# Rebalancing the early phase: the first exchange of the edge-key sort, and the split of node statistics between the Vector and Scalar engines

A Trainium2 kernel in Tile, reviewed for correctness before it was run.

## The reference

~~~python
import numpy as np
import jax
import jax.numpy as jnp
def _softmax(x, axis=-1):
    return jax.nn.softmax(x, axis=axis)
def _gelu(x):
    return jax.nn.gelu(x, approximate=True)
def _silu(x):
    return jax.nn.silu(x)
def _sigmoid(x):
    return jax.nn.sigmoid(x)
def _layernorm(x, axis=-1, eps=1e-05):
    m = jnp.mean(x, axis=axis, keepdims=True)
    v = jnp.var(x, axis=axis, keepdims=True)
    return (x - m) / jnp.sqrt(v + eps)
def _scatter_add(tgt, idx, src, axis=0):
    return tgt.at[idx].add(src)
def _segment_sum(src, seg, n):
    return jax.ops.segment_sum(src, seg, n)
kernel_name = 'mk_gnn_ffn_d1_gnn_r8_89cf0d'
def setup_inputs(seed: int=0):
    np.random.seed(seed)
    _w = jnp.asarray
    def _rec_inputs():
        import jax
        import jax.numpy as jnp
        _gk = jax.random.key(seed)
        x = -0.0003713 + 1 * jax.random.normal(jax.random.fold_in(_gk, 1), (6250, 256), jnp.float32)
        src = jax.random.randint(jax.random.fold_in(_gk, 2), (100000,), 0, 6250, jnp.int32)
        dst = jnp.minimum((6250 * jax.random.uniform(jax.random.fold_in(_gk, 3), (100000,)) ** 2.0).astype(jnp.int32), 49999)
        _o = jnp.argsort(dst, stable=True)
        src = src[_o]
        dst = dst[_o]
        return (x, src, dst)
    x, src, dst = _rec_inputs()
    def _L0_gnn_setup():
        import jax, jax.numpy as jnp
        import numpy as np
        N_NODES = 6250
        IN_DIM = 256
        OUT_DIM = 128
        NUM_HEADS = 2
        N_EDGES = 100000
        def _gat_forward(x, edge_index, W_w, W_b, a):
            N = x.shape[0]
            H, D = (NUM_HEADS, OUT_DIM)
            Wh = (x @ W_w + W_b).reshape(N, H, D)
            src, dst = (edge_index[0], edge_index[1])
            a_src, a_dst = (a[:D], a[D:])
            s = jnp.einsum('nhd,d->nh', Wh, a_src)
            t = jnp.einsum('nhd,d->nh', Wh, a_dst)
            e = jax.nn.leaky_relu(s[src] + t[dst], negative_slope=0.2)
            m = jax.ops.segment_max(e, src, num_segments=N)
            ex = jnp.exp(e - m[src])
            denom = jax.ops.segment_sum(ex, src, num_segments=N)
            alpha = ex / denom[src]
            agg = jax.ops.segment_sum(alpha[:, :, None] * Wh[dst], src, num_segments=N)
            deg = jax.ops.segment_sum(jnp.ones_like(src, dtype=Wh.dtype), src, num_segments=N)
            h_prime = jnp.where(deg[:, None, None] > 0, agg, Wh)
            return h_prime.reshape(N, H * D)
        key = jax.random.key(seed)
        k1, k2, k3, k4, k5 = jax.random.split(key, 5)
        x = jax.random.normal(k1, (N_NODES, IN_DIM), dtype=jnp.float32)
        edge_index = jax.random.randint(k2, (2, N_EDGES), 0, N_NODES, dtype=jnp.int64)
        fan = IN_DIM + OUT_DIM * NUM_HEADS
        W_w = jax.random.uniform(k3, (IN_DIM, OUT_DIM * NUM_HEADS), dtype=jnp.float32, minval=-np.sqrt(6.0 / fan), maxval=np.sqrt(6.0 / fan))
        W_b = jnp.zeros((OUT_DIM * NUM_HEADS,), dtype=jnp.float32)
        fa = 1 + 2 * OUT_DIM
        a = jax.random.uniform(k4, (2 * OUT_DIM,), dtype=jnp.float32, minval=-np.sqrt(6.0 / fa), maxval=np.sqrt(6.0 / fa))
        return {'x': x, 'edge_index': edge_index, 'W_w': W_w, 'W_b': W_b, 'a': a}
    _L0_gnn_all = _L0_gnn_setup()
    _L0_gnn_in = {k: v for k, v in _L0_gnn_all.items() if k in ('W_w', 'W_b', 'a')}
    del _L0_gnn_all
    def _L0_ffn_setup():
        import jax, jax.numpy as jnp
        import numpy as np
        C = 256
        HID = 1024
        E = 8
        TEMP = 1.0
        key = jax.random.key(seed)
        ks = jax.random.split(key, 7)
        x = jax.random.normal(ks[0], (8, 2048, C), dtype=jnp.float32)
        W1 = jax.random.normal(ks[1], (C, HID), dtype=jnp.float32) * 0.02
        b1 = jnp.zeros((HID,), dtype=jnp.float32)
        Wg = jax.random.normal(ks[2], (HID, E), dtype=jnp.float32) * 0.02
        bg = jnp.zeros((E,), dtype=jnp.float32)
        Wd = jax.random.normal(ks[3], (E, HID, C), dtype=jnp.float32) * 0.02
        bd = jnp.zeros((E, C), dtype=jnp.float32)
        return {'x': x, 'W1': W1, 'b1': b1, 'Wg': Wg, 'bg': bg, 'Wd': Wd, 'bd': bd}
    _L0_ffn_all = _L0_ffn_setup()
    _L0_ffn_in = {k: v for k, v in _L0_ffn_all.items() if k in ('W1', 'b1', 'Wg', 'bg', 'Wd', 'bd')}
    del _L0_ffn_all
    return {'x': x, 'src': src, 'dst': dst, 'L0_gnn_W_w': _L0_gnn_in['W_w'], 'L0_gnn_W_b': _L0_gnn_in['W_b'], 'L0_gnn_a': _L0_gnn_in['a'], 'L0_ffn_W1': _L0_ffn_in['W1'], 'L0_ffn_b1': _L0_ffn_in['b1'], 'L0_ffn_Wg': _L0_ffn_in['Wg'], 'L0_ffn_bg': _L0_ffn_in['bg'], 'L0_ffn_Wd': _L0_ffn_in['Wd'], 'L0_ffn_bd': _L0_ffn_in['bd']}
def reference(x, src, dst, L0_gnn_W_w, L0_gnn_W_b, L0_gnn_a, L0_ffn_W1, L0_ffn_b1, L0_ffn_Wg, L0_ffn_bg, L0_ffn_Wd, L0_ffn_bd):
    import jax
    import jax.numpy as jnp
    def _L0_gnn_ref(x, edge_index, W_w, W_b, a):
        import jax, jax.numpy as jnp
        import numpy as np
        N_NODES = 6250
        IN_DIM = 256
        OUT_DIM = 128
        NUM_HEADS = 2
        N_EDGES = 100000
        def _gat_forward(x, edge_index, W_w, W_b, a):
            N = x.shape[0]
            H, D = (NUM_HEADS, OUT_DIM)
            Wh = (x @ W_w + W_b).reshape(N, H, D)
            src, dst = (edge_index[0], edge_index[1])
            a_src, a_dst = (a[:D], a[D:])
            s = jnp.einsum('nhd,d->nh', Wh, a_src)
            t = jnp.einsum('nhd,d->nh', Wh, a_dst)
            e = jax.nn.leaky_relu(s[src] + t[dst], negative_slope=0.2)
            m = jax.ops.segment_max(e, src, num_segments=N)
            ex = jnp.exp(e - m[src])
            denom = jax.ops.segment_sum(ex, src, num_segments=N)
            alpha = ex / denom[src]
            agg = jax.ops.segment_sum(alpha[:, :, None] * Wh[dst], src, num_segments=N)
            deg = jax.ops.segment_sum(jnp.ones_like(src, dtype=Wh.dtype), src, num_segments=N)
            h_prime = jnp.where(deg[:, None, None] > 0, agg, Wh)
            return h_prime.reshape(N, H * D)
        return _gat_forward(x, edge_index, W_w, W_b, a)
    def _L0_ffn_ref(x, W1, b1, Wg, bg, Wd, bd):
        import jax, jax.numpy as jnp
        import numpy as np
        C = 256
        HID = 1024
        E = 8
        TEMP = 1.0
        orig_shape = x.shape
        xf = x.reshape(-1, orig_shape[-1])
        H = jax.nn.gelu(xf @ W1 + b1, approximate=False)
        probs = jax.nn.softmax((H @ Wg + bg) / TEMP, axis=-1)
        assign = jnp.argmax(probs, axis=-1)
        out = jnp.zeros_like(xf)
        for e in range(Wd.shape[0]):
            y = H @ Wd[e] + bd[e]
            sel = (assign == e)[:, None]
            out = out + jnp.where(sel, probs[:, e:e + 1] * y, 0.0)
        return out.reshape(orig_shape)
    edge_index = jnp.stack([src, dst])
    x = x + _L0_gnn_ref(_layernorm(x, axis=-1), edge_index, L0_gnn_W_w, L0_gnn_W_b, L0_gnn_a)
    x = x + _L0_ffn_ref(_layernorm(x, axis=-1)[None], L0_ffn_W1, L0_ffn_b1, L0_ffn_Wg, L0_ffn_bg, L0_ffn_Wd, L0_ffn_bd)[0]
    return x
~~~

## The kernel before

This version passed the check below.

Parts that the change does not touch are left out, as marked.

~~~python
import struct
from contextlib import ExitStack
import concourse.bass as bass
import concourse.tile as tile
from concourse import mybir
from concourse.bass import ds
from concourse.masks import make_identity
from concourse._compat import with_exitstack
F32 = mybir.dt.float32
BF16 = mybir.dt.bfloat16
I32 = mybir.dt.int32
U16 = mybir.dt.uint16
AF = mybir.ActivationFunctionType
ALU = mybir.AluOpType
AX = mybir.AxisListType
PSUM = bass.MemoryType.PSUM
DRAM = bass.MemoryType.DRAM
DVE = mybir.EngineType.DVE
PE = mybir.EngineType.PE
SP = mybir.EngineType.SP
P = 128
def of_bits(bits):
    return struct.unpack("<f", struct.pack("<I", bits))[0]
BIG = 1.0e30
TINY = 1.0e-30
# ... lines 26 to 43 left out
):
    nc = tc.nc
    N, C = x.shape
    E = src.shape[0]
    HC = W.shape[1]
    D = a.shape[0] // 2
    H = HC // D
    HID = W1.shape[1]
    NX = Wg.shape[1]
    KC = C // P
    KH = HID // P
    EPS = 1e-5
    SLOPE = 0.2
    NB = -(-N // P)
    E0 = E // P
    ES = -(-E // (16 * P)) * 16
    KQ = -(-ES // P)
    KR = ES // KQ
    assert KR * KQ == ES
    HB, HK = 2, 4
    HOT = HB * P
    ND, NC, WIN = 12, 3, HK + 40
    NR = WIN - HK - ND
    KS = ES + WIN
    NS = NC * P
    T = ND + NC
    QS = [0, 5, 10, T]
    HT = 5
    D2 = D + H
    TW = H * D2
    SE = D2 + D
    FB = 4
    NPH = -(-(NB - 1) // FB) + 1
    G = P // 4
    RW = C + 4
    RD = HID + C + 2
    CAP = (-(-N // P) + 1) * P
    SPARE = NX * CAP
    NMAX = 2 * NX
    TILES = (N + NX * (P - 1)) // P - 1
    LAG = NX * P // 2
    SPREAD = 60.0
    NWIN = -(-P * KS // WIN)
    PAIRS = NB // 2
    const = ctx.enter_context(tc.tile_pool(name="const", bufs=1))
    dram = ctx.enter_context(tc.tile_pool(name="scratch", bufs=1, space=DRAM))
    dram4 = ctx.enter_context(tc.tile_pool(name="scratch4", bufs=4, space=DRAM))
    table = dram.tile([N, TW], F32, name="table")
    keys = dram.tile([NWIN, WIN], I32, name="keys")
    waiting = dram.tile([PAIRS, P, 2, C], F32, name="waiting")
    terms = dram.tile([NB * 2 * H, P], F32, name="terms")
    empty = dram.tile([P, RD], F32, name="empty")
    by_expert = dram.tile([SPARE + P, RD], F32, name="by_expert")
    ident = const.tile([P, P], F32, name="ident")
    make_identity(nc, ident)
    iota_s = const.tile([P, NS], F32, name="iota_s")
# ... lines 100 to 102 left out
    iota_p = const.tile([P, 1], F32, name="iota_p")
    nc.gpsimd.iota(iota_p, pattern=[[0, 1]], base=0, channel_multiplier=1,
                   allow_small_or_imprecise_dtypes=True)
    slot_of = const.tile([P, NC], F32, name="slot_of")
    nc.gpsimd.iota(slot_of, pattern=[[P, NC]], base=0, channel_multiplier=1,
                   allow_small_or_imprecise_dtypes=True)
    ones = const.tile([P, 1], F32, name="ones")
    nc.vector.memset(ones, 1.0)
    token = const.tile([P, NB], F32, name="token")
    nc.gpsimd.iota(token, pattern=[[P, NB]], base=0, channel_multiplier=1,
                   allow_small_or_imprecise_dtypes=True)
    before_bf = const.tile([P, P], BF16, name="before_bf")
    nc.vector.tensor_scalar(before_bf, iota_r, iota_p, None, op0=ALU.is_gt)
    upto_bf = const.tile([P, P], BF16, name="upto_bf")
    nc.vector.tensor_scalar(upto_bf, iota_r, iota_p, None, op0=ALU.is_ge)
    iota_p128 = const.tile([P, 1], F32, name="iota_p128")
    nc.vector.tensor_scalar(iota_p128, iota_p, float(P), None, op0=ALU.add)
    ones_bf = const.tile([P, P], BF16, name="ones_bf")
    nc.gpsimd.memset(ones_bf, 1.0)
    bd3 = const.tile([3, NX * C], BF16, name="bd3")
    first_f = const.tile([P, NB + 1], F32, name="first_f")
    nc.gpsimd.iota(first_f[:, 0:1], pattern=[[0, 1]], base=0, channel_multiplier=KS,
                   allow_small_or_imprecise_dtypes=True)
    first = const.tile([P, NB + 1], I32, name="first")
    iota_bf = const.tile([P, HOT], BF16, name="iota_bf")
    nc.vector.tensor_copy(iota_bf, iota_s[:, :HOT])
    hot_x = const.tile([P, HB, TW], F32, name="hot_x")
    hot_e = const.tile([P, HB, 2, H], F32, name="hot_e")
    cnt = const.tile([P, NB], F32, name="cnt")
    late = const.tile([P, NB, 3], F32, name="late")
    den_all = const.tile([P, NB, H], F32, name="den_all")
    nc.gpsimd.memset(den_all, 1.0)
    bad = const.tile([P, 4], F32, name="bad")
    bias = const.tile([P, C], F32, name="bias")
    src_term = const.tile([P, NB, 2 * H, 3], BF16, name="src_term")
    def rows_of(b):
        return min(P, N - b * P)
    def rsqrt(pool, o, var, name):
        n = list(var.shape)
        ve = pool.tile(n, F32, name=name + "ve")
        nc.vector.tensor_scalar(ve, var, EPS, None, op0=ALU.add)
        gi = pool.tile(n, I32, name=name + "gi")
# ... lines 145 to 147 left out
        sq = pool.tile(n, F32, name=name + "sq")
# ... lines 149 to 152 left out
    def thirds(o, v, pool, name):
        piece = pool.tile([3, v.shape[-1]], BF16, name=name, bufs=1)
# ... lines 155 to 162 left out
    with ExitStack() as edges:
# ... lines 164 to 167 left out
        kp = edges.enter_context(tc.tile_pool(name="keyp", bufs=2))
        gp = edges.enter_context(tc.tile_pool(name="gath", bufs=4))
        ep = edges.enter_context(tc.tile_pool(name="edge", bufs=2))
        fc = edges.enter_context(tc.tile_pool(name="ffnc", bufs=1))
        fw = edges.enter_context(tc.tile_pool(name="ffnw", bufs=2))
        pfix = edges.enter_context(tc.tile_pool(name="pfix", bufs=1, space=PSUM))
        ps2 = edges.enter_context(tc.tile_pool(name="eps2", bufs=2, space=PSUM))
        pff = edges.enter_context(tc.tile_pool(name="pff", bufs=3, space=PSUM))
        fix = pfix.tile([P, 512], F32, name="fix")
# ... lines 177 to 179 left out
        sp = pre.enter_context(tc.tile_pool(name="sort", bufs=1))
        wp = pre.enter_context(tc.tile_pool(name="projw", bufs=3))
        gpool = pre.enter_context(tc.tile_pool(name="projg", bufs=3))
        def early(t, fn, *args):
            at((t - TG) / TS, 0, fn, *args)
        TG, TS = 106.0, 2.0
        def load_edges(name, v, fill):
            t = sp.tile([KR, KQ, P], I32, name=name)
# ... lines 188 to 197 left out
        w_sb = sp.tile([P, KC, TW], F32, name="w_sb")
# ... lines 199 to 201 left out
        a_bc = sp.tile([P, 2 * D], F32, name="a_bc")
        nc.scalar.dma_start(out=a_bc, in_=a.partition_broadcast(P))
        nc.scalar.dma_start(out=bias, in_=Wb.partition_broadcast(P))
        keya = sp.tile([P, KQ * P], F32, name="keya")
        keyb = sp.tile([P, ES], F32, name="keyb")
        flat = keys.rearrange("n w -> (n w)")
        filler = sp.tile([P, KS - ES], I32, name="filler")
        nc.gpsimd.memset(filler, 0x47E0007F)
        blank = sp.tile([P, RD // 2], F32, name="blank")
        nc.gpsimd.memset(blank, 0.0)
        nc.gpsimd.memset(blank[:, RD // 2 - 1:], float(N))
        ones_sq = sp.tile([P, P], F32, name="ones_sq")
        nc.gpsimd.memset(ones_sq, 1.0)
        mean_of = sp.tile([P, P], F32, name="mean_of")
# ... lines 216 to 223 left out
        def deal_keys():
            for q0 in range(0, KQ, 4):
                n = min(4, KQ - q0)
                pk = ps2.tile([P, 512], F32, name="pm")
# ... lines 228 to 230 left out
                dealt.append((pk, q0 * KR, n * KR))
        def exchange_dealt(o):
            for pk, c0, n in dealt:
                v = pk[:, :n].rearrange("p (n s) -> p n s", s=2)
# ... lines 235 to 278 left out
        def first_window():
            few = sp.tile([P, HK], F32, name="few")
            n = sp.tile([P, 1], F32, name="few_n")
# ... lines 282 to 285 left out
        sq = sp.tile([P, KC, H], F32, name="sq")
        tops = sp.tile([P, H], F32, name="tops")
        top = sp.tile([P, 1], F32, name="top")
        low = sp.tile([P, 2], F32, name="low")
        z_bias = sp.tile([P, 2, H], F32, name="z_bias")
        junk2 = sp.tile([P, D], F32, name="junk2")
        def center():
            p_m = ps2.tile([P, 512], F32, name="pm")[:, :HC].rearrange("p (h c) -> p h c", h=H)
# ... lines 294 to 297 left out
                nc.vector.tensor_sub(w[k], w[k], p_m)
        def columns(k):
            for h in range(H):
                v = bias[:, h * D:(h + 1) * D] if k == KC else w_sb[:, k, h * D2:h * D2 + D]
                for j, av in ((0, a_bc[:, D:]), (1, a_bc[:, :D])):
                    o = z_bias[:, j, h:h + 1] if k == KC else w_sb[:, k, (D, SE)[j] + h:(D, SE)[j] + h + 1]
                    nc.vector.scalar_tensor_tensor(junk2, v, 1.0, av, op0=ALU.mult, op1=ALU.mult, accum_out=o)
        def bound():
            nc.vector.tensor_mul(sq, w_sb[:, :, D:D2], w_sb[:, :, D:D2])
            p_sq = ps2.tile([P, 512], F32, name="pm")
            for k in range(KC):
                nc.tensor.matmul(p_sq[:, :H], ones_sq, sq[:, k, :], start=(k == 0), stop=(k == KC - 1))
            nc.scalar.activation(tops, p_sq[:, :H], AF.Sqrt, scale=1.001 * C)
        def bias_terms():
            nc.vector.tensor_reduce(top, tops, AX.X, ALU.max)
            nc.vector.tensor_scalar(low[:, 0:1], top, -1.0, None, op0=ALU.mult)
            nc.vector.tensor_scalar(low[:, 1:2], top, -SLOPE, None, op0=ALU.mult)
            nc.vector.tensor_add(z_bias[:, 0], z_bias[:, 0], z_bias[:, 1])
            nc.vector.tensor_scalar(z_bias[:, 0], z_bias[:, 0], top, None, op0=ALU.add)
            nc.vector.tensor_scalar(bad[:, 2:3], top, SPREAD / 2, None, op0=ALU.is_gt)
        CH, ACT_ST, SHARED = 4, 16, 12
        z_all = sp.tile([P, NB, H], F32, name="z_all")
        mv = sp.tile([P, NB, 2], F32, name="mv")
        rs = sp.tile([P, NB], F32, name="rs")
        node = {}
        def load_x(name, b0):
            n = min(NB, b0 + CH) - b0
            xg = node[name, b0] = gpool.tile([P, CH, C], F32, name=name, bufs={"xs": 5, "xg": 3}[name])
            nf = n if rows_of(b0 + n - 1) == P else n - 1
            if nf < n:
                nc.gpsimd.memset(xg[:, nf:n], 0.0)
                b = b0 + nf
                nc.sync.dma_start(out=xg[:rows_of(b), nf, :], in_=x[b * P:b * P + rows_of(b), :])
            if nf:
                nc.sync.dma_start(out=xg[:, :nf], in_=x[b0 * P:(b0 + nf) * P, :].rearrange("(t p) c -> p t c", p=P))
        def chunk(name, b):
            return node[name, b - b % CH][:, b % CH, :]
        def stats(b):
            st = wp.tile([P, 6], F32, name="st")
            nc.vector.bn_stats(st, chunk("xs", b))
            nc.vector.bn_aggr(mv[:, b, :], st)
        sums_x = sp.tile([P, NB], F32, name="sums_x")
        def act_sum(b):
            junk = wp.tile([P, C], F32, name="junka", bufs=1)
# ... lines 342 to 345 left out
        def act_var(b):
            junk = wp.tile([P, C], F32, name="junka", bufs=1)
            nc.scalar.activation(junk, chunk("xs", b), AF.Square, scale=C ** -0.5,
                                 bias=sums_x[:, b:b + 1], accum_out=mv[:, b, 1:2])
        def scales(b0, b1):
            n = b1 - b0
            r = rs[:, b0:b1]
            ve = sp.tile([P, NB], F32, name="n1ve")[:, :n]
            gi = sp.tile([P, NB], I32, name="n1gi")[:, :n]
            sq = sp.tile([P, NB], F32, name="n1sq")[:, :n]
# ... lines 356 to 364 left out
        def n_turn(b):
            pT = node["pT", b] = ps2.tile([P, 512], F32, name="pm")
            xg = chunk("xs" if b < SHARED else "xg", b)
            for k in range(KC):
                nc.tensor.transpose(pT[:, k * P:(k + 1) * P], xg[:, k * P:(k + 1) * P], ident)
        def n_turned(b):
            xT = node["xT", b] = wp.tile([P, KC * P], F32, name="xT")
            nc.scalar.copy(xT, node.pop(("pT", b))[:, :KC * P])
        def n_project(b):
            pW = node["pW", b] = pff.tile([P, 512], F32, name="pf")
# ... lines 375 to 378 left out
        def n_row(b):
            if b % CH == 0:
                node["tb", b] = gpool.tile([P, CH, TW], F32, name="tb")
            nc.scalar.activation(chunk("tb", b), node.pop(("pW", b))[:, :TW], AF.Identity, scale=rs[:, b:b + 1])
        def n_store(b0):
            n = min(NB, b0 + CH) - b0
            tb = node["tb", b0][:, :n]
            nc.scalar.copy(z_all[:, b0:b0 + n, :], tb[:, :, SE:])
# ... lines 387 to 394 left out
        fac = sp.tile([P, NB, 2, H], F32, name="fac")
# ... lines 396 to 401 left out
        def node_rows():
            pr = ps2.tile([P, 512], F32, name="pm")
            rows = sp.tile([P, 2, P], F32, name="rows")
# ... lines 405 to 414 left out
                nc.vector.tensor_copy(hot_e[:, g], hot_x[:, g, :].rearrange("p (a c) -> p a c", a=2)[:, :, D:])
            nc.vector.memset(hot_x[:, :, D:D2], 1.0)
        def node_terms():
            for i in range(3):
                nc.vector.tensor_copy(src_term[:, :, :, i], facf)
                if i < 2:
                    nc.vector.tensor_sub(facf, facf, src_term[:, :, :, i])
        early(0.08, center)
        for k in range(KC):
            early(0.1, columns, k)
        early(0.2, bound)
        early(0.25, make_keys)
        early(0.3, columns, KC)
        early(0.32, bias_terms)
        early(7, keep_gaps)
        NODE, XN0 = 1.6, 9.0
        for i, (d, flip) in enumerate(steps):
            t = 11 + 1.7 * i if i < 18 else 41.6 + 1.02 * (i - 18)
            if i == 0:
                early(0.4, deal_keys)
                early(t, exchange_dealt, bufs[1])
            else:
                early(t, exchange, bufs[i], bufs[i + 1], d, flip)
        early(t + 1.02, keep_keys)
        early(t + 1.03, first_window)
        for h in range(2):
            early(60 + h, lambda h=h: nc.sync.dma_start(out=empty[:, h * RD // 2:(h + 1) * RD // 2], in_=blank))
        when = {}
        n0, n1, n2, n4 = 4, 8, 12, NB - 1 - ACT_ST
        for b in [*range(n0), *range(n1, n4), NB - 1]:
            when[b] = 0.26 + 0.001 * b if b < n0 else 11.1 + 0.8 * (min(b, n4) - n1)
            early(when[b], stats, b)
        for f0, f1, t0, step in ((n0, n1, 8.0, 0.7), (n4, NB - 1, 13, 2.2)):
            for j, b in enumerate(range(f0, f1)):
                t = t0 + step * j
                when[b] = t
                early(t, act_sum, b)
                c = b % CH
                if c == CH - 1:
                    early(t + 0.1, act_mean, b - c, CH)
                early(t0 + step * (j - c + CH) + (0.2 if f1 == n1 else 0.7) + (0.1 if f1 == n1 else step) * c, act_var, b)
        for b0 in range(0, NB, CH):
            early(max(0.05 + 0.001 * b0, when[b0] - 9), load_x, "xs", b0)
        for c0, c1, t in ((0, n0, 0.27), (n0, n2, 15), (n2, n4, 31), (n4, NB, 58.5)):
            todo = scales(c0, c1)
            for i in range(12):
                early(t + (0.001 if c0 == 0 else 0.12) * i, next, todo, None)
        for b in range(NB):
            t = XN0 + NODE * b
            if b % CH == 0 and b >= SHARED:
                early(max(0.06, t - 12), load_x, "xg", b)
            early(t + 1.0, n_turn, b)
            early(t + 2.2, n_turned, b)
            early(t + 3.4, n_project, b)
            early(t + 6.4, n_row, b)
            if b % CH == CH - 1 or b == NB - 1:
                early(t + 6.5, n_store, b - b % CH)
        early(TG - 0.8, node_factors)
        early(TG - 0.6, node_rows)
# ... lines 474 to 476 left out
        def weights():
            pre.close()
            wts = edges.enter_context(tc.tile_pool(name="wts", bufs=1))
            wt["w1"] = wts.tile([P, KC, HID], F32, name="w1_sb")
            nc.sync.dma_start(out=wt["w1"], in_=W1.rearrange("(k p) f -> p k f", p=P))
            wt["b1"] = wts.tile([P, KH], F32, name="b1_sb")
            wt["wg"] = wts.tile([P, KH, G], F32, name="wg_sb")
# ... lines 484 to 487 left out
            wt["bg"] = wts.tile([P, NX], F32, name="bg_bc")
            nc.sync.dma_start(out=wt["bg"], in_=bg.partition_broadcast(P))
            wt["wd"] = wts.tile([P, NX * KH * C], F32, name="wd_sb")
            wt["fold"] = wts.tile([P, NX], F32, name="fold")
# ... lines 492 to 509 left out
        def window(b):
            win[b] = kp.tile([P, WIN], I32, name="win")
# ... lines 512 to 515 left out
        def measure(b):
            w = win[b].bitcast(F32)
            mine = kp.tile([P, WIN - HK], F32, name="mine")
            mark = 0x40000000 + ((b + 1) << 21)
            c1 = cnt[:, b:b + 1]
            c2 = kp.tile([P, 1], F32, name="c2")
# ... lines 522 to 528 left out
            over = kp.tile([P, 1], BF16, name="over")
            nc.vector.tensor_scalar(over, c1, float(-ND), 0.0, op0=ALU.add, op1=ALU.max)
            dsti = kp.tile([P, T], I32, name="dsti", bufs=5)
# ... lines 532 to 534 left out
        def prefix(b):
            p_o = kept[b]["po"] = pff.tile([P, 512], F32, name="pf")[:, :3]
# ... lines 537 to 539 left out
        def prefix_out(b):
            nc.scalar.copy(late[:, b, :], kept[b].pop("po"))
            rest = kept[b]["rest"] = kp.tile([P, NR + 1], F32, name="rest")
            nc.scalar.copy(rest[:, NR:], late[:, b, 0:1])
        def split(b):
            w = win.pop(b)
            rest_i = kp.tile([P, NR], I32, name="rest_i")
            nc.vector.tensor_single_scalar(rest_i, w[:, HK + ND:], 0x1FFFFF, op=ALU.bitwise_and)
            nc.vector.tensor_scalar(kept[b]["rest"][:, :NR], rest_i, float(1 << 21), None, op0=ALU.add)
            pick = kp.tile([P, NS], F32, name="pick", bufs=1)
            nc.vector.tensor_scalar(pick, iota_s, late[:, b, 0:1], None, op0=ALU.is_ge)
            nc.vector.scalar_tensor_tensor(pick, iota_s, late[:, b, 2:3], pick, op0=ALU.is_lt, op1=ALU.mult)
            place_i = kp.tile([P, HK + ND], I32, name="place_i")
            nc.vector.tensor_single_scalar(place_i, w[:, :HK + ND], 255, op=ALU.bitwise_and)
            loc = kp.tile([P, T], F32, name="loc", bufs=5)
            nc.vector.scalar_tensor_tensor(loc[:, :ND], iota_r[:, :ND], cnt[:, b:b + 1], place_i[:, HK:],
                                           op0=ALU.is_lt, op1=ALU.mult)
            hot_i = kp.tile([P, HK], I32, name="hot_i")
            nc.vector.tensor_single_scalar(hot_i, w[:, :HK], 8, op=ALU.logical_shift_right)
            pair = kp.tile([P, HK], F32, name="pair")
            nc.vector.tensor_scalar(pair, hot_i, float(0x400000 + (b << 13)), None, op0=ALU.subtract)
            kept[b].update(loc=loc, pick=pick, pair=pair, place=place_i)
        def pick_pairs(b):
            pair, place_i = kept[b].pop("pair"), kept[b].pop("place")
            d, p = kept[b]["both"] = [kp.tile([P, HK, w], BF16, name=n, bufs=1) for n, w in (("dests", HOT), ("places", P))]
# ... lines 565 to 575 left out
        def load_terms(b):
            tm = kept[b]["tm"] = ep.tile([P, 2, H, P], F32, name="tm", bufs=1)
            nc.sync.dma_start(out=tm.rearrange("p a h s -> p (a h s)"),
                              in_=terms[b * 2 * H:(b + 1) * 2 * H, :].rearrange("r s -> (r s)").partition_broadcast(P))
        def scale_terms(b, g):
            tm = kept[b]["tm"]
            if g == 0:
                kept[b]["wt"] = ep.tile([P, 2, HB, H, P], F32, name="wt", bufs=1)
# ... lines 584 to 599 left out
        def judge():
# ... lines 601 to 606 left out
            p_bad = pff.tile([P, 512], F32, name="pf")[:1, :4]
            nc.tensor.matmul(p_bad, ones, bad, start=True, stop=True)
            odd_f = fc.tile([1, 1], F32, name="odd_f")
# ... lines 610 to 612 left out
        def gather_late(b):
            k = kept[b]
            k["pm"] = ps2.tile([P, 512], F32, name="pm")
# ... lines 616 to 618 left out
        def choose(b):
# ... lines 620 to 622 left out
            col = kp.tile([P, NC], F32, name="col")
            nc.vector.tensor_sub(col, slot_of, pk[:, :, NR])
            hit = kp.tile([P, NC, NR], F32, name="hit")
# ... lines 626 to 628 left out
            got = kp.tile([P, NC], F32, name="got")
            nc.vector.tensor_reduce(got, hit, AX.X, ALU.add)
            got_i = kp.tile([P, NC], I32, name="got_i")
# ... lines 632 to 635 left out
        def spread(b):
# ... lines 637 to 639 left out
            lT = kp.tile([T, P], BF16, name="lT")
            nc.scalar.copy(lT, pl)
            lrow = dram4.tile([T, P], BF16, name="lrow")
            nc.sync.dma_start(out=lrow, in_=lT)
            k["lbc"] = kp.tile([P, T * P], BF16, name="lbc", bufs=1)
# ... lines 645 to 648 left out
        def factors(b):
            k = kept[b]
            k["ps"] = ps2.tile([P, 512], F32, name="pm")
# ... lines 652 to 656 left out
        def factor_sums(b):
            k = kept[b]
            k["fs"] = ep.tile([P, T, 2 * H], F32, name="fs")
            p_s = k["ps"][:, :T * 2 * H * 3].rearrange("p (t a i) -> p t a i", t=T, i=3)
            nc.vector.tensor_reduce(k["fs"], p_s, AX.X, ALU.add)
        def fetch(b, q):
            wg = gp.tile([P, HT, TW], F32, name="wg")
# ... lines 664 to 669 left out
        def owned(b):
            r = rows_of(b)
            own[b] = ep.tile([P, C], F32, name="own", bufs=1)
# ... lines 673 to 676 left out
        def compare_back(b, q):
            hot = ep.tile([P, HT, P], F32, name="hot", bufs=3)
# ... lines 679 to 683 left out
        def weigh(b, q):
# ... lines 685 to 689 left out
            fe = ep.tile([P, HT, 2, H], F32, name="fe")[:, :n]
# ... lines 691 to 695 left out
        def add_up(b, q):
            wg, hot = rows.pop((b, q))
            if q == 0:
                sums[b] = ps2.tile([P, SE], F32, name="p_a")
# ... lines 700 to 702 left out
        def finish(b):
# ... lines 704 to 707 left out
            if i == 0:
                res[k] = {"rows": fw.tile([P, FB, RW], F32, name="res"),
                          "mom": fw.tile([P, FB, 2], F32, name="mom")}
# ... lines 711 to 716 left out
            den = ep.tile([P, H], F32, name="den")
# ... lines 718 to 723 left out
            st = ep.tile([P, 6], F32, name="st2")
            nc.vector.bn_stats(st[:r], o[:, :C])
            nc.vector.bn_aggr(res[k]["mom"][:r, i, :], st[:r])
        order = fc.tile([P, NX], F32, name="order")
        nc.gpsimd.iota(order, pattern=[[-1, NX]], base=NX, channel_multiplier=0,
                       allow_small_or_imprecise_dtypes=True)
        heads = fc.tile([P, NX], F32, name="heads")
        nc.gpsimd.iota(heads, pattern=[[CAP, NX]], base=P, channel_multiplier=0,
                       allow_small_or_imprecise_dtypes=True)
        count = fc.tile([P, NX], F32, name="count")
        nc.vector.tensor_copy(count, heads)
        done = fc.tile([P, NX], F32, name="done")
        nc.vector.tensor_scalar(done, heads, 1.0 / P, None, op0=ALU.mult)
        seen = {}
        idle = fc.tile([1, 1], F32, name="idle")
        put_off, late_y = [], {}
        put_off_idx = fc.tile([P, 2 * PAIRS], I32, name="put_off_idx")
        over = fc.tile([1, 1], F32, name="over")
# ... lines 742 to 750 left out
        hT = fc.tile([P, KH, FB * P], F32, name="hT")
        def normed(v):
            xn = fw.tile([P, C], F32, name="xnf", bufs=4)
            nc.scalar.activation(xn, v[:, :C], AF.Identity, bias=v[:, C + 2:C + 3], scale=v[:, C + 3:C + 4])
            return xn
        def turn(xns):
            pT = pff.tile([P, 512], F32, name="pf")
# ... lines 758 to 765 left out
        def hidden(xT, n, js):
            w = n * P
            for j in js:
                ph = pff.tile([P, 512], F32, name="pf")
# ... lines 770 to 789 left out
        def g_turned(k, i):
            if i == 0:
                res[k]["xT"] = fw.tile([P, KC, FB * P], F32, name="xT", bufs=1)
# ... lines 793 to 795 left out
        def g_logits(k):
            w = len(blocks_of(k)) * P
            plg = res[k]["plg"] = pff.tile([P, 512], F32, name="pf")
# ... lines 799 to 802 left out
        def g_logits_out(k):
            w = len(blocks_of(k)) * P
            lgT = res[k]["lgT"] = fw.tile([P, KC, FB * P], F32, name="xT", bufs=1)[:, 0, :]
            nc.scalar.copy(lgT[:, :w], res[k].pop("plg")[:, :w])
        def g_fold(k):
            lgT = res[k].pop("lgT")
            pl = res[k]["pl"] = pff.tile([P, 512], F32, name="pf")
            for n, _ in enumerate(blocks_of(k)):
                nc.tensor.matmul(pl[:, n * NX:(n + 1) * NX], lgT[:, n * P:(n + 1) * P], wt["fold"], start=True, stop=True)
        def g_bias(k):
            n = len(blocks_of(k))
            res[k]["lg"] = fw.tile([P, FB, NX], F32, name="lg")
# ... lines 815 to 817 left out
        def g_max(k):
            nb = len(blocks_of(k))
            lg = res[k]["lg"][:, :nb]
            mx = res[k]["mx"] = fw.tile([P, FB], F32, name="mx")
# ... lines 822 to 826 left out
        def g_choose(k):
# ... lines 828 to 831 left out
            sx = fw.tile([P, FB], F32, name="sx")[:, :nb]
# ... lines 833 to 841 left out
            oh = res[k]["oh"] = fw.tile([P, FB, NX], BF16, name="oh")
# ... lines 843 to 848 left out
        def g_count(k):
            nb = len(blocks_of(k))
            ohf = res[k]["oh"][:, :nb].rearrange("p b e -> p (b e)")
            pr = res[k]["pr"] = pff.tile([P, 512], F32, name="pf")
            nc.tensor.matmul(pr[:, :nb * NX], before_bf, ohf, start=True, stop=True)
            nc.tensor.matmul(pr[:, 64:64 + nb * NX], ones_bf, ohf, start=True, stop=True)
        def g_place(k):
# ... lines 856 to 859 left out
            at = fw.tile([P, FB + 1, NX], F32, name="at")
# ... lines 861 to 866 left out
            place = fw.tile([P, FB], F32, name="place")
            nc.vector.tensor_reduce(place[:, :nb], at[:, :nb], AX.X, ALU.add)
            place_i = res[k]["place"] = fw.tile([P, FB], I32, name="place_i")
            nc.vector.tensor_copy(place_i[:, :nb], place[:, :nb])
        def turn_half(o, rows, h):
            pT = pff.tile([P, 512], F32, name="pf")
# ... lines 873 to 875 left out
        def room(late):
            if not late:
                return fw.tile([P, RD], F32, name="row", bufs=4)
            return gp.tile([P, HT, TW], F32, name="wg").rearrange("p t c -> p (t c)")[:, :RD]
# ... lines 880 to 893 left out
        def tabulate(k, n, last):
            full_i = fw.tile([P, NX], I32, name="full_i")
            nc.vector.tensor_scalar(full_i, count, float(P - 1 if last else 0), None, op0=ALU.add)
            nc.vector.tensor_single_scalar(full_i, full_i, 7, op=ALU.logical_shift_right)
            upto = fw.tile([P, NX + 1], F32, name="upto")
            nc.vector.memset(upto[:, :1], 0.0)
            avail = fw.tile([P, NX], F32, name="avail")
# ... lines 901 to 907 left out
            shift = fw.tile([P, NX], F32, name="shift")
            nc.vector.tensor_sub(shift, done, upto[:, :NX])
            nc.vector.tensor_add(done, shift, upto[:, 1:])
            past = fw.tile([P, NMAX, NX + 1], F32, name="past")[:, :n]
            nc.vector.tensor_tensor(past, upto.unsqueeze(1).to_broadcast([P, n, NX + 1]),
                                    iota_s[:, :n].unsqueeze(2).to_broadcast([P, n, NX + 1]), op=ALU.is_le)
            tab_f = fw.tile([P, 2, NMAX], F32, name="tab_f")[:, :, :n]
            nc.vector.tensor_reduce(tab_f[:, 0, :], past[:, :, 1:], AX.X, ALU.add)
            which = fw.tile([P, NMAX, NX], F32, name="which")[:, :n]
            nc.vector.tensor_sub(which, past[:, :, :NX], past[:, :, 1:])
            pickd = fw.tile([P, NMAX, NX], F32, name="pickd")[:, :n]
# ... lines 919 to 921 left out
            spare = fw.tile([P, NMAX], F32, name="spare")[:, :n]
# ... lines 923 to 926 left out
            who = res[k]["who"] = fw.tile([1, NMAX, 2], I32, name="who")
            nc.vector.tensor_scalar(who[:, :n, 0], tab_f[:1, 0, :], float(KH * C), None, op0=ALU.mult)
            nc.vector.tensor_scalar(who[:, :n, 1], tab_f[:1, 0, :], float(C), None, op0=ALU.mult)
            where = res[k]["where"] = fw.tile([P, NMAX], I32, name="where")
# ... lines 931 to 952 left out
        def w_turn(k, i):
            sr = res[k]["sr", i]
            for h in range(2):
                half = res[k]["half", i, h] = fw.tile([P, 4, P], F32, name="half", bufs=3)
                turn_half(half.rearrange("p j t -> p (j t)"), lambda j: sr[:, j * P:(j + 1) * P], h)
        def w_expert(k, i):
# ... lines 959 to 966 left out
            py = res[k]["py", i] = pff.tile([P, 512], F32, name="pf")
# ... lines 968 to 973 left out
        def w_out(k, i):
            sr = res[k].pop(("sr", i))
            idx = res[k]["idx", i] = (put_off_idx[:, len(put_off):len(put_off) + 1] if k < NPH - 2 else
                                      fw.tile([P, 1], I32, name="idx"))
# ... lines 978 to 981 left out
            y = res[k]["y", i] = fw.tile([P, C], F32, name="y", bufs=2)
# ... lines 983 to 988 left out
        def late_load(j):
            n = min(2, len(put_off) - 2 * j)
            late_y[j] = ep.tile([P, HT, P], F32, name="hot", bufs=3).rearrange("p t c -> p (t c)")[:, :n * C]
# ... lines 992 to 1103 left out
):
    keep = ctx.enter_context(tc.tile_pool(name="keep", bufs=1))
    odd = keep.tile([1, 1], I32, name="odd")
# ... lines 1107 to 1128 left out
):
    nc = tc.nc
    N, C = x.shape
    E = src.shape[0]
    HC = W.shape[1]
    D = a.shape[0] // 2
    H = HC // D
    HID = W1.shape[1]
    NX = Wg.shape[1]
    KC = C // P
    KH = HID // P
    EPS = 1e-5
    SLOPE = 0.2
    NB = -(-N // P)
    NBP = NB + 1
    EC = -(-E // P)
    G = 4
    NT = -(-((EC * P + NBP * (P - 1)) // P) // G) * G
    DA = D + 1
    TW = H * DA + H
    AW = H * DA
    SW = 2 * H
    NBLK = 4
    cuts = [EC * i // NBLK for i in range(NBLK + 1)]
    const = ctx.enter_context(tc.tile_pool(name="g_const", bufs=1))
    dram = ctx.enter_context(tc.tile_pool(name="g_scratch", bufs=1, space=DRAM))
    table = dram.tile([N, TW], F32, name="table")
    slots = dram.tile([P * NT, 2], I32, name="slots")
    ident = const.tile([P, P], F32, name="ident")
    make_identity(nc, ident)
    iota_r = const.tile([P, P], F32, name="iota_r")
    nc.gpsimd.iota(iota_r, pattern=[[1, P]], base=0, channel_multiplier=0,
                   allow_small_or_imprecise_dtypes=True)
    iota_p = const.tile([P, 1], F32, name="iota_p")
    nc.gpsimd.iota(iota_p, pattern=[[0, 1]], base=0, channel_multiplier=1,
                   allow_small_or_imprecise_dtypes=True)
    eps_t = const.tile([P, 1], F32, name="eps_t")
    nc.vector.memset(eps_t, EPS)
    nbig = const.tile([P, 1], F32, name="nbig")
    nc.vector.memset(nbig, -BIG)
    acc = const.tile([P, NBP * AW], F32, name="acc")
    accv = acc.rearrange("p (b h d) -> p b h d", h=H, d=DA)
    state = const.tile([P, NBP * SW], F32, name="state")
    statev = state.rearrange("p (b s) -> p b s", s=SW)
    norm2 = const.tile([P, NB, 2], F32, name="norm2")
    loc = const.tile([P, NT], F32, name="loc")
    rec = const.tile([P, NT, 2], I32, name="rec")
    tile_blk = const.tile([1, NT], I32, name="tile_blk")
# ... lines 1177 to 1180 left out
    def norm_of(pool, stats_in, rows, name):
        st = pool.tile([P, len(stats_in), 6], F32, name=name + "st")
        for i, v in enumerate(stats_in):
            nc.vector.bn_stats(st[:rows, i, :], v)
        mv = pool.tile([P, 2], F32, name=name + "mv")
        nc.vector.bn_aggr(mv[:rows], st[:rows].rearrange("p a s -> p (a s)"))
        rs = pool.tile([P, 1], F32, name=name + "rs")
# ... lines 1188 to 1190 left out
    with ExitStack() as sort:
        sp = sort.enter_context(tc.tile_pool(name="g_sort", bufs=1))
        sw = sort.enter_context(tc.tile_pool(name="g_sortw", bufs=2))
        sps = sort.enter_context(tc.tile_pool(name="g_sortps", bufs=1, space=PSUM))
        def load_edges(name, v, fill):
            t = sp.tile([P, EC], I32, name=name)
# ... lines 1197 to 1205 left out
        empty = sp.tile([P, NT, 2], I32, name="empty")
# ... lines 1207 to 1209 left out
        blk_i = sp.tile([P, EC], I32, name="blk_i")
        nc.vector.tensor_single_scalar(blk_i, src_i, 7, op=ALU.arith_shift_right)
        blk = sp.tile([P, EC], BF16, name="blk")
        nc.vector.tensor_copy(blk, blk_i)
        edge = sp.tile([P, EC, 2], I32, name="edge")
        nc.vector.tensor_single_scalar(edge[:, :, 0], src_i, P - 1, op=ALU.bitwise_and)
        nc.vector.tensor_copy(edge[:, :, 1], dst_i)
        before = sp.tile([P, P], F32, name="before")
        nc.vector.tensor_scalar(before, iota_r, iota_p, None, op0=ALU.is_gt)
        upto = sp.tile([P, P], F32, name="upto")
        nc.vector.tensor_scalar(upto, iota_r, iota_p, None, op0=ALU.is_ge)
        ones = sp.tile([P, P], F32, name="ones")
        nc.vector.memset(ones, 1.0)
        cnt = sp.tile([P, NBLK, NBP], F32, name="cnt")
        for k in range(NBLK):
            c0, c1 = cuts[k], cuts[k + 1]
            for b in range(NBP):
                eq = sw.tile([P, c1 - c0], BF16, name="eq1")
                nc.vector.tensor_scalar(eq, blk[:, c0:c1], float(b), None, op0=ALU.is_equal,
                                        op1=ALU.add, accum_out=cnt[:, k, b:b + 1])
        row = sp.tile([P, NBP], F32, name="row")
# ... lines 1231 to 1233 left out
        def tiles_of(total, n, name):
            ti = sp.tile([n, total.shape[1]], I32, name=name + "_i")
            nc.vector.tensor_scalar(ti, total, float(P - 1), None, op0=ALU.add)
            nc.vector.tensor_single_scalar(ti, ti, 7, op=ALU.arith_shift_right)
            tf = sp.tile([n, total.shape[1]], F32, name=name)
            nc.vector.tensor_copy(tf, ti)
            return tf
        p_all = sps.tile([P, NBP], F32, name="p_all")
        nc.tensor.matmul(p_all, ones, row, start=True, stop=True)
        p_pre = sps.tile([P, NBP], F32, name="p_pre")
        nc.tensor.matmul(p_pre, before, row, start=True, stop=True)
        nt_all = tiles_of(p_all, P, "nt_all")
        last = sp.tile([P, NBP], F32, name="last")
        nc.vector.tensor_tensor_scan(last, nt_all, nt_all, 0.0, op0=ALU.add, op1=ALU.max)
        base = sp.tile([P, NBLK, NBP], F32, name="base")
# ... lines 1249 to 1253 left out
        p_col = sps.tile([NBP, 1], F32, name="p_col", tag="col")
        nc.tensor.matmul(p_col, row, ones[:, :1], start=True, stop=True)
        nt_col = tiles_of(p_col, NBP, "nt_col")
        p_end = sps.tile([NBP, 1], F32, name="p_end", tag="col")
        nc.tensor.matmul(p_end, upto[:NBP, :NBP], nt_col, start=True, stop=True)
        end = sp.tile([NBP, 1], F32, name="end")
        nc.vector.tensor_copy(end, p_end)
        iota_t = sp.tile([NBP, NT], F32, name="iota_t")
        nc.gpsimd.iota(iota_t, pattern=[[1, NT]], base=0, channel_multiplier=0,
                       allow_small_or_imprecise_dtypes=True)
        past = sp.tile([NBP, NT], F32, name="past")
        nc.vector.tensor_scalar(past, iota_t, end, None, op0=ALU.is_ge)
        for t0 in range(0, NT, 512):
            t1 = min(NT, t0 + 512)
            p_map = sps.tile([1, t1 - t0], F32, name="p_map")
            nc.tensor.matmul(p_map, ones[:NB, :1], past[:NB, t0:t1], start=True, stop=True)
            nc.vector.tensor_copy(tile_blk[:, t0:t1], p_map)
        slot = sp.tile([P, EC], F32, name="slot")
        nc.vector.memset(slot, 0.0)
        addr = sp.tile([P, EC], I32, name="addr")
        for k in range(NBLK):
            c0, c1 = cuts[k], cuts[k + 1]
            for b in range(NBP):
                eq = sw.tile([P, c1 - c0], BF16, name="eq2")
                nc.vector.tensor_scalar(eq, blk[:, c0:c1], float(b), None, op0=ALU.is_equal)
                run = sw.tile([P, c1 - c0], F32, name="run")
# ... lines 1280 to 1282 left out
            s_i = sw.tile([P, c1 - c0], I32, name="s_i")
            nc.vector.tensor_scalar(s_i, slot[:, c0:c1], -1.0, None, op0=ALU.add)
            t_i = sw.tile([P, c1 - c0], I32, name="t_i")
# ... lines 1286 to 1297 left out
        cp = sort.enter_context(tc.tile_pool(name="g_projc", bufs=1))
        wp = sort.enter_context(tc.tile_pool(name="g_projw", bufs=3))
        pps = sort.enter_context(tc.tile_pool(name="g_projps", bufs=2, space=PSUM))
        w_sb = cp.tile([P, KC, HC], F32, name="w_sb")
        nc.scalar.dma_start(out=w_sb, in_=W.rearrange("(k p) c -> p k c", p=P))
        wb_bc = cp.tile([P, HC], F32, name="wb_bc")
        nc.scalar.dma_start(out=wb_bc, in_=Wb.partition_broadcast(P))
        a_bc = cp.tile([P, 2 * D], F32, name="a_bc")
        nc.scalar.dma_start(out=a_bc, in_=a.partition_broadcast(P))
        for b in range(NB):
            r = rows_of(b)
            xt = wp.tile([P, C], F32, name="xt", bufs=6)
            nc.sync.dma_start(out=xt[:r], in_=x[b * P:b * P + r, :])
            mv, rs = norm_of(wp, [xt[:r]], r, "n1")
            xn = wp.tile([P, C], F32, name="xn")
            nc.vector.tensor_scalar(xn[:r], xt[:r], mv[:r, 0:1], rs[:r], op0=ALU.subtract, op1=ALU.mult)
            pT = pps.tile([P, KC, P], F32, name="pT")
            for k in range(KC):
                nc.tensor.transpose(pT[:, k, :r], xn[:r, k * P:(k + 1) * P], ident[:r, :r])
            xT = wp.tile([P, KC, P], F32, name="xT")
            nc.scalar.copy(xT[:, :, :r], pT[:, :, :r])
            pW = pps.tile([P, HC], F32, name="pW")
            for k in range(KC):
                nc.tensor.matmul(pW[:r], xT[:, k, :r], w_sb[:, k, :], start=(k == 0), stop=(k == KC - 1))
            tb = wp.tile([P, TW], F32, name="tb")
# ... lines 1323 to 1326 left out
            junk = wp.tile([P, D], F32, name="junk")
# ... lines 1328 to 1338 left out
    wts = ctx.enter_context(tc.tile_pool(name="g_wts", bufs=1))
    w1_sb = wts.tile([P, KC, HID], F32, name="w1_sb")
    nc.sync.dma_start(out=w1_sb, in_=W1.rearrange("(k p) f -> p k f", p=P))
    b1_sb = wts.tile([P, KH], F32, name="b1_sb")
    with nc.allow_non_contiguous_dma(reason="one small load"):
        nc.sync.dma_start(out=b1_sb, in_=b1.rearrange("(j p) -> p j", p=P))
    wg_sb = wts.tile([P, KH, NX], F32, name="wg_sb")
    nc.sync.dma_start(out=wg_sb, in_=Wg.rearrange("(j p) e -> p j e", p=P))
    bg_bc = wts.tile([P, NX], F32, name="bg_bc")
    nc.sync.dma_start(out=bg_bc, in_=bg.partition_broadcast(P))
    bd_sb = wts.tile([NX, C], F32, name="bd_sb")
    nc.sync.dma_start(out=bd_sb, in_=bd)
    wd_sb = wts.tile([P, KH, NX, C], F32, name="wd_sb")
    for e in range(NX):
        nc.sync.dma_start(out=wd_sb[:, :, e, :], in_=Wd[e].rearrange("(j p) c -> p j c", p=P))
    with ExitStack() as edges:
        gp = edges.enter_context(tc.tile_pool(name="g_gath", bufs=3))
        ep = edges.enter_context(tc.tile_pool(name="g_edge", bufs=2))
        ps1 = edges.enter_context(tc.tile_pool(name="g_eps1", bufs=1, space=PSUM))
        ps4 = edges.enter_context(tc.tile_pool(name="g_eps4", bufs=4, space=PSUM))
        def leaky(o, v):
            nc.vector.scalar_tensor_tensor(o, v, SLOPE, v, op0=ALU.mult, op1=ALU.max)
        def scores(t0):
            wg = gp.tile([P, G, TW], F32, name="wg")
            for g in range(G):
                nc.gpsimd.indirect_dma_start(
                    out=wg[:, g, :], out_offset=None, in_=table[:, :],
                    in_offset=bass.IndirectOffsetOnAxis(ap=rec[:, t0 + g, 1:2], axis=0))
            p_src = ps1.tile([P, G, P], F32, name="p_src")
            p_t = ps1.tile([P, G, H, P], F32, name="p_t")
            for g in range(G):
                nc.tensor.transpose(p_src[:, g, :], loc[:, t0 + g:t0 + g + 1].to_broadcast([P, P]), ident)
                for h in range(H):
                    nc.tensor.transpose(p_t[:, g, h, :],
                                        wg[:, g, H * DA + h:H * DA + h + 1].to_broadcast([P, P]), ident)
            hotT = ep.tile([P, G, P], F32, name="hotT")
            nc.vector.tensor_scalar(hotT, p_src, iota_p, None, op0=ALU.is_equal)
            pen = ep.tile([P, G, P], F32, name="pen")
            nc.scalar.activation(pen, hotT, AF.Identity, bias=nbig, scale=BIG)
            tm_in = ep.tile([P, G, H, P], F32, name="tm_in")
            nc.vector.tensor_add(tm_in, p_t, pen.unsqueeze(2).to_broadcast([P, G, H, P]))
            tm = ep.tile([P, G, H], F32, name="tm")
            nc.vector.tensor_reduce(tm, tm_in, AX.X, ALU.max)
            _, blk_of = nc.values_load_multi_w_load_instructions(
                tile_blk[0:1, t0:t0 + G], engines=[DVE], min_val=0, max_val=NB,
                skip_runtime_bounds_check_because="a count of the NB blocks that end before the tile")
            mo = ep.tile([P, G, SW], F32, name="mo")
# ... lines 1386 to 1389 left out
            lo = ep.tile([P, G, H], F32, name="lo")
            nc.vector.tensor_add(lo, mo[:, :, :H], s_n)
            leaky(lo, lo)
            sm = ep.tile([P, G, SW], F32, name="sm")
            nc.vector.tensor_copy(sm[:, :, :H], s_n)
            mn = ep.tile([P, G, H], F32, name="mn")
# ... lines 1396 to 1399 left out
            keep = ep.tile([P, G, H], F32, name="keep", bufs=3)
            nc.scalar.activation(keep, lo, AF.Exp)
            p_sm = ps1.tile([P, G, SW], F32, name="p_sm")
            for g in range(G):
                nc.tensor.matmul(p_sm[:, g, :], hotT[:, g, :], sm[:, g, :], start=True, stop=True)
            return t0, wg, blk_of, keep, p_sm
        def weigh(t0, wg, blk_of, keep, p_sm):
            z = ep.tile([P, G, H], F32, name="z")
# ... lines 1408 to 1411 left out
            ex = ep.tile([P, G, H], F32, name="ex")
            nc.scalar.activation(ex, z, AF.Exp)
            parts = []
            for g in range(G):
                hot = ep.tile([P, H, P], F32, name="hot", bufs=4)
                p_ag = ps4.tile([P, H, DA], F32, name="p_ag")
                for h in range(H):
                    nc.vector.tensor_scalar(hot[:, h, :], iota_r, loc[:, t0 + g:t0 + g + 1],
                                            ex[:, g, h:h + 1], op0=ALU.is_equal, op1=ALU.mult)
                    nc.tensor.matmul(p_ag[:, h, :], hot[:, h, :], wg[:, g, h * DA:(h + 1) * DA],
# ... lines 1422 to 1430 left out
        scored, weighed = scores(0), None
        for t0 in range(G, NT + G, G):
            if weighed:
                add_up(*weighed)
            now, scored = scored, scores(t0) if t0 < NT else None
            weighed = weigh(*now)
        add_up(*weighed)
    with ExitStack() as fin:
        fp = fin.enter_context(tc.tile_pool(name="g_fin", bufs=4))
        for b in range(NB):
            r = rows_of(b)
            xt = fp.tile([P, C], F32, name="xt2")
            nc.sync.dma_start(out=xt[:r], in_=x[b * P:b * P + r, :])
            wh = fp.tile([P, H, DA], F32, name="wh")
            nc.sync.dma_start(out=wh[:r].rearrange("p h d -> p (h d)"), in_=table[b * P:b * P + r, :H * DA])
            av = accv[:r, b]
            lone = fp.tile([P, 1], F32, name="lone")
            nc.vector.tensor_scalar(lone[:r], av[:, 0, D:], 0.0, None, op0=ALU.is_equal)
            den = fp.tile([P, H], F32, name="den")
# ... lines 1450 to 1459 left out
    with ExitStack() as ffn:
        fc = ffn.enter_context(tc.tile_pool(name="g_ffnc", bufs=1))
        fw = ffn.enter_context(tc.tile_pool(name="g_ffnw", bufs=2))
        fo = ffn.enter_context(tc.tile_pool(name="g_ffno", bufs=3))
        q1 = ffn.enter_context(tc.tile_pool(name="g_fps1", bufs=1, space=PSUM))
        q2 = ffn.enter_context(tc.tile_pool(name="g_fps2", bufs=2, space=PSUM))
        order = fc.tile([P, NX], F32, name="order")
        nc.gpsimd.iota(order, pattern=[[-1, NX]], base=NX, channel_multiplier=0,
                       allow_small_or_imprecise_dtypes=True)
        for b0 in range(0, NB, 4):
# ... lines 1470 to 1472 left out
            xT = fw.tile([P, KC, 4 * P], F32, name="xT2")
            xns = []
            for b, r in zip(bs, rows):
                xn = fo.tile([P, C], F32, name="xn2", bufs=6)
# ... lines 1477 to 1481 left out
            for k in range(KC):
                pT = q1.tile([P, 4 * P], F32, name="pT2")
# ... lines 1484 to 1486 left out
            hT = fw.tile([P, KH, 4 * P], F32, name="hT")
            for j in range(KH):
                ph = q2.tile([P, 4 * P], F32, name="ph")
# ... lines 1490 to 1494 left out
            pl = q1.tile([P, 4, NX], F32, name="pl")
            lg = fw.tile([P, 4, NX], F32, name="lg")
# ... lines 1497 to 1503 left out
            mx = fw.tile([P, 4], F32, name="mx")
            nc.vector.tensor_reduce(mx[:, :nb], lg[:, :nb], AX.X, ALU.max)
            pr = fw.tile([P, 4, NX], F32, name="pr")
            nc.vector.tensor_sub(pr[:, :nb], lg[:, :nb], mx[:, :nb].unsqueeze(2).to_broadcast([P, nb, NX]))
            nc.scalar.activation(pr[:, :nb], pr[:, :nb], AF.Exp)
            sx = fw.tile([P, 4], F32, name="sx")
# ... lines 1510 to 1513 left out
            gt = fw.tile([P, 4, NX], F32, name="gt")
# ... lines 1515 to 1522 left out
            for i, (b, r) in enumerate(zip(bs, rows)):
                pg = q1.tile([NX, P], F32, name="pg")
                nc.tensor.transpose(pg[:, :r], gt[:r, i, :], ident[:r, :r])
                gT = fo.tile([NX, P], F32, name="gT")
                nc.scalar.copy(gT[:, :r], pg[:, :r])
                pb = q1.tile([P, C], F32, name="pb")
                nc.tensor.matmul(pb[:r], gT[:, :r], bd_sb, start=True, stop=True)
                y = fo.tile([P, C], F32, name="y")
# ... lines 1531 to 1533 left out
                for e in range(0, NX, 2):
                    py = q2.tile([P, 2, C], F32, name="py")
# ... lines 1536 to 1542 left out
_INS = ['x', 'src', 'dst', 'L0_gnn_W_w', 'L0_gnn_W_b', 'L0_gnn_a', 'L0_ffn_W1', 'L0_ffn_b1',
        'L0_ffn_Wg', 'L0_ffn_bg', 'L0_ffn_Wd', 'L0_ffn_bd']
_OUTS = [((6250, 256), 'float32')]
def kernel(**inputs):
# ... lines 1547 to 1553 left out
    for name in _INS:
        a = _np.ascontiguousarray(inputs[name])
        arrays[f"in_{name}_dram"] = a
        args.append(nc.dram_tensor(f"in_{name}_dram", a.shape, _mybir.dt.from_np(a.dtype), kind="ExternalInput").ap())
    for i, (shape, dtype) in enumerate(_OUTS):
        dt = _mybir.dt.from_np(_np.dtype(dtype))
        args.append(nc.dram_tensor(f"out_{i}_dram", shape, dt, kind="ExternalOutput").ap())
# ... lines 1561 to 1566 left out
~~~

## The change

The edit retimes the work before the edge loop. The first exchange of the key sort, which reads the dealt keys straight from PSUM, moves from time 11 to the opening stretch, so that VectorE does it before the node statistics and both `pm` banks come free before node projection starts. Four more node blocks have their mean and variance taken on ScalarE (`ACT_ST` 16 to 20). Those blocks are spaced 1.8 apart instead of 2.2, so they still end before their scale factors are due.

~~~diff
--- before.py
+++ after.py
@@ -314,9 +314,9 @@
             nc.vector.tensor_scalar(low[:, 1:2], top, -SLOPE, None, op0=ALU.mult)
             nc.vector.tensor_add(z_bias[:, 0], z_bias[:, 0], z_bias[:, 1])
             nc.vector.tensor_scalar(z_bias[:, 0], z_bias[:, 0], top, None, op0=ALU.add)
             nc.vector.tensor_scalar(bad[:, 2:3], top, SPREAD / 2, None, op0=ALU.is_gt)
-        CH, ACT_ST, SHARED = 4, 16, 12
+        CH, ACT_ST, SHARED = 4, 20, 12
         z_all = sp.tile([P, NB, H], F32, name="z_all")
         mv = sp.tile([P, NB, 2], F32, name="mv")
         rs = sp.tile([P, NB], F32, name="rs")
         node = {}
@@ -431,9 +431,9 @@
         for i, (d, flip) in enumerate(steps):
             t = 11 + 1.7 * i if i < 18 else 41.6 + 1.02 * (i - 18)
             if i == 0:
                 early(0.4, deal_keys)
-                early(t, exchange_dealt, bufs[1])
+                early(0.255, exchange_dealt, bufs[1])
             else:
                 early(t, exchange, bufs[i], bufs[i + 1], d, flip)
         early(t + 1.02, keep_keys)
         early(t + 1.03, first_window)
@@ -443,9 +443,9 @@
         n0, n1, n2, n4 = 4, 8, 12, NB - 1 - ACT_ST
         for b in [*range(n0), *range(n1, n4), NB - 1]:
             when[b] = 0.26 + 0.001 * b if b < n0 else 11.1 + 0.8 * (min(b, n4) - n1)
             early(when[b], stats, b)
-        for f0, f1, t0, step in ((n0, n1, 8.0, 0.7), (n4, NB - 1, 13, 2.2)):
+        for f0, f1, t0, step in ((n0, n1, 8.0, 0.7), (n4, NB - 1, 13, 1.8)):
             for j, b in enumerate(range(f0, f1)):
                 t = t0 + step * j
                 when[b] = t
                 early(t, act_sum, b)
~~~

## The check

The check is the build for the chip, then a run in the instruction-level simulator with its race detector on. The run must end, and the outputs must be finite and agree with the reference within bounds. The ways it can end:

A. it passes
B. a data race: two accesses to the same memory (SBUF, PSUM or DRAM) that nothing orders, a PSUM bank conflict among them
C. a semaphore race: a wait that different increments can meet, or an increment or clear that is not ordered with a wait and can change what the wait sees
D. deadlock or hang: instructions wait on each other for ever, whether the build finds the cycle, the simulator stops, or the run times out
E. NaN or inf turns up in an output or on the way
F. wrong values: finite, but they differ from the reference by more than the check allows
G. a read of memory that was never written or still holds another tile's data, or an access out of bounds
H. the build refuses the kernel: no space, an operand or instruction that the hardware rules do not allow, or a check of the builder such as low-precision accumulation
I. the chip stops the program with an error

## The review, before the run

The functions given to `early(t, fn, ...)` build the program in the order of their times. The order must be fine-grained. `stats` at 0.26 looks up `node["xs", 0]`, which `load_x` at 0.05 fills although it is registered later. The first scale steps, from 0.27, are only 0.001 apart. A time is therefore also a Python execution order.

**Key sort (least trusted).** `deal_keys` is still registered with `early(0.4, deal_keys)`. It transposes the keys into two `pm` banks and records each with `dealt.append((pk, q0 * KR, n * KR))`. `exchange_dealt` consumes that record with `for pk, c0, n in dealt:`.
- With E = 100000, ES = 784, KQ = 7 and KR = 112. The list should hold two entries, of 448 and 336 columns.
- The new line is `early(0.255, exchange_dealt, bufs[1])`. In scheduler units that is -52.8725, against -52.8 for `deal_keys` and -52.875 for `make_keys`.
- So the exchange runs after `make_keys` but before `deal_keys`. No shown line fills `dealt` earlier, so the list is empty, the loop makes zero trips, and no instruction writes `bufs[1]`.
- Tile cannot repair this. Its dependencies come from traced instructions, and the min/max instructions of step 0 are never traced. `deal_keys` later fills two PSUM tiles that nobody reads.
- Step 1, at 12.7, is `exchange(bufs[1], bufs[2], ...)`. It reads all 128 partitions of a buffer that step 0 should have produced.

The definition of `bufs` is left out, which leaves two cases.
- If `bufs[1]` is `keyb`, the tile has no write at all before that read, so it does not even have a slot.
- If it is `keya`, it probably holds only the undealt keys, in KR = 112 partitions. Partitions 112 to 127 were then never written.

Either way the first consumer reads unwritten bytes. The simulator would supply NaN there, or the read is refused earlier. Finite but wrong values are unlikely.

**PSUM `pm`, two slots.** `center` and `bound` are finished with theirs before 0.4. `deal_keys` takes both slots, and with no reader they are released after the PE writes. `n_turn(0)` at 10.0 can then proceed. No bank conflict and no slot cycle appears.

**Scalar statistics.** NB = 49, so `n4` goes from 32 to 28, still a multiple of `CH`. Blocks 28 to 47 form five whole chunks.
- Each `act_mean` falls at the fourth sum plus 0.1. The chunk's first `act_var` comes at the fourth sum plus 1.8 + 0.7, which is later.
- The last `act_var` is at 13 + 1.8·23 + 0.7 = 55.1, before `scales(n4, NB)` at 58.5.
- Those twelve scale steps end at 59.82. `n_row(28)` is at 9 + 44.8 + 6.4 = 60.2, so `rs` is traced before its reader, with a margin of 0.38.
- For blocks 12 to 27, the last `stats` is at 26.3, before scales at 31 to 32.32. `n_row(12)` is at 34.6. Block 48 has its statistics at 27.1. Safe.

**`xs`, five slots.** The load order becomes 0, 4, 8, 28, 12, 16, 32, 20, 24, 48, 36, 40, 44.
- Chunk 16 needs a slot by 17.5, and chunk 0 is last read by `n_turn(3)` at 14.8.
- Chunk 32 needs one by 20.2, and chunk 12 ends at 16.7.
- Chunk 20 needs one by 20.7, and chunk 16 ends at 19.9.
- Chunk 24 needs one by 23.9, and chunk 4 ends at 21.2.
- Chunk 48 needs one by 27.1, and chunk 20 ends at 23.1.

The later chunks have room, so no deadlock is seen.

**Races, semaphores, shapes.** No manual semaphore, new operand, dtype or shape is introduced. Tile orders the conflicting accesses of the instructions moved here, once they are traced. Numerics change only in which engine computes four more blocks, by a path already used for twenty.

The whole judgement rests on 0.255 being less than 0.4. What is uncertain is how the unwritten sort buffer is reported.

Chances: A 6%, B 1%, C 1%, D 7%, E 22%, F 6%, G 46%, H 10%, I 1%.

Forecast: G

## The result

The version read memory that it had not written, or went out of bounds.

~~~text
RuntimeError: Attempt to read data for sbuf tensor keyb_174 (id: 34) accessed memory that's uninitialized
~~~

## The repair

A later version passed the same check. Against the failing version:

~~~diff
--- before.py
+++ after.py
@@ -425,19 +425,19 @@
         early(0.2, bound)
         early(0.25, make_keys)
         early(0.3, columns, KC)
         early(0.32, bias_terms)
         early(7, keep_gaps)
         NODE, XN0 = 1.6, 9.0
         for i, (d, flip) in enumerate(steps):
             t = 11 + 1.7 * i if i < 18 else 41.6 + 1.02 * (i - 18)
             if i == 0:
-                early(0.4, deal_keys)
+                early(0.252, deal_keys)
                 early(0.255, exchange_dealt, bufs[1])
             else:
                 early(t, exchange, bufs[i], bufs[i + 1], d, flip)
         early(t + 1.02, keep_keys)
         early(t + 1.03, first_window)
         for h in range(2):
             early(60 + h, lambda h=h: nc.sync.dma_start(out=empty[:, h * RD // 2:(h + 1) * RD // 2], in_=blank))
         when = {}
         n0, n1, n2, n4 = 4, 8, 12, NB - 1 - ACT_ST
~~~

## Why

**The fault.** The first argument to `early(t, fn, ...)` is a time, and that time decides when each Python function is called to trace its instructions. Two of these functions form a producer and a consumer:

- `deal_keys` puts the keys into PSUM tiles named `pm` (the lines that fill them are left out) and records each with `dealt.append((pk, q0 * KR, n * KR))`.
- `exchange_dealt` is given `bufs[1]` and begins `for pk, c0, n in dealt:`.

In the version before, the first ran at 0.4 and the second at `t`, which is 11 for `i == 0`. The change moved only the consumer, to `early(0.255, exchange_dealt, bufs[1])`. The producer stayed at `early(0.4, deal_keys)`.

**Order of events.** By `at((t - TG) / TS, ...)` with TG = 106 and TS = 2:

- `make_keys` at 0.25 stands at -52.875.
- `exchange_dealt` at 0.255 stands at -52.8725.
- `deal_keys` at 0.4 stands at -52.8.

With KQ = 7 and KR = 112, `dealt` should hold two entries, of 448 and 336 columns, together ES = 784. When `exchange_dealt` is called, no shown line has appended anything. Its loop makes no trip, so the instructions of step 0 that write `bufs[1]` are never traced.

Tile orders only traced instructions, so it has nothing to wait for. `deal_keys` later fills its PSUM tiles, but the function that should read them has already run. The next step, `early(t, exchange, bufs[i], bufs[i + 1], d, flip)` with `i = 1`, is given `bufs[1]` first and `bufs[2]` second, so by the order of the arguments `bufs[1]` is its source.

The tool reports that a read of `keyb_174` touched uninitialised memory. `keyb` is declared `sp.tile([P, ES], F32, name="keyb")`, exactly the width of the two dealt pieces. This fits `bufs[1]` being `keyb`.

**The repair.** One line changes: `early(0.4, deal_keys)` becomes `early(0.252, deal_keys)`. That is -52.874, after `make_keys` and before `exchange_dealt`. The list is then full when the exchange walks it, the writes to `bufs[1]` are traced, and Tile can order them after the instructions that fill the PSUM tiles and before step 1. This cures the fault and does not merely silence the check: the missing instructions are back in the program, and no memset or other filler was added.

**What is not involved.** The repair leaves `ACT_ST` at 20, the spacing of 1.8 and the time 0.255 as they were, and that version passed. So the new split of the statistics has no part in the failure. Moving the exchange early is not itself wrong; it had to take its producer along.

**What is not settled.** The definition of `bufs` and the body of `exchange` are left out, and the message names a tensor but no instruction. That the failing read belongs to step 1 is an inference. The message also does not tell whether all of `keyb` was unwritten at that point or only a part.

## On a chip

It would very probably do harm on a chip too: the first exchange is absent from the program, so the sort would go on from whatever bytes that SBUF buffer held and would lose the real keys. This rests on the code, since the instructions were never built; no chip run is shown, and what the leftover bytes would lead to later is not known.

## The review in hindsight

The review named the cause and the right letter. The deciding step was to read the times as Python execution order and then compare two of them: "So the exchange runs after `make_keys` but before `deal_keys`." From there it followed the empty list through to zero trips and an unwritten `bufs[1]`, and explained why Tile could not help.

It covered two candidates for `bufs[1]`, `keyb` and `keya`, and the message naming `keyb` fits its first case. One remark there is stronger than the evidence: it said that such a tile "does not even have a slot". The tool spoke of an uninitialised read of a tensor with a name and an id, not of a missing slot. The printed code does not show whether some other line had written part of `keyb`.

Its checks of the Scalar statistics and of the `xs` slots found no fault. The repaired version kept those lines and passed, which agrees.

## What to carry to other kernels

When a kernel is traced from a schedule of times, moving one function also moves its Python side effects. List what it reads from shared lists and dictionaries, and check that each producer is still called earlier. A loop over a list that is still empty traces nothing and raises no error, and Tile cannot order writes that were never traced. The fault can then appear at a later reader, here as unwritten memory; where the buffer had been written before, it could instead be old data.
